# A change to a kernel

A Trainium2 kernel in raw Bass. Each change is traced through the code before it is run; then its result is given, and at the end why.

## The inputs

From the reference program:

~~~python
kernel_name = 'mk_conv_attn_hybrid_d4_conv_nhwc96_849c28'
~~~

The reference program's inputs, by name, type and shape:

~~~text
x: float32 [4, 64, 64, 96]
L0_conv_W_in: float32 [384, 96]
L0_conv_b_in: float32 [384]
L0_conv_s_in: float32 [384, 1]
L0_conv_move0_b: float32 [192]
L0_conv_conv_W: float32 [192, 192, 3, 3]
L0_conv_conv_b: float32 [192]
L0_conv_rp_b0: float32 [192]
L0_conv_prelu_a: float32 [192]
L0_conv_rp_b1: float32 [192]
L0_conv_Wl: float32 [4, 38, 192]
L0_conv_bl: float32 [4, 38]
L0_conv_sl: float32 [4, 38, 1]
L0_conv_Wd: float32 [4, 192, 6]
L0_conv_bd: float32 [4, 192]
L0_conv_sd: float32 [4, 192, 1]
L0_conv_dt_bias: float32 [768]
L0_conv_A_logs: float32 [768, 16]
L0_conv_Ds: float32 [768]
L0_conv_ln_w: float32 [192]
L0_conv_ln_b: float32 [192]
L0_conv_W_out: float32 [96, 192]
L0_conv_b_out: float32 [96]
L0_conv_s_out: float32 [96, 1]
L1_conv_in_proj_w: float32 [768, 192]
L1_conv_conv_w: float32 [384, 1, 3, 3]
L1_conv_conv_b: float32 [384]
L1_conv_x_proj_w: float32 [4, 44, 384]
L1_conv_dt_w: float32 [4, 384, 12]
L1_conv_dt_b: float32 [4, 384]
L1_conv_A_logs: float32 [1536, 16]
L1_conv_Ds: float32 [1536]
L1_conv_out_norm_w: float32 [384]
L1_conv_out_norm_b: float32 [384]
L1_conv_out_proj_w: float32 [192, 384]
L2_attn_w1: float32 [192, 96]
L2_attn_bn1_gamma: float32 [192]
L2_attn_bn1_beta: float32 [192]
L2_attn_bn1_mean: float32 [192]
L2_attn_bn1_var: float32 [192]
L2_attn_r: float32 [192, 192]
L2_attn_i: float32 [192, 192]
L2_attn_rb: float32 [192]
L2_attn_ib: float32 [192]
L2_attn_w2: float32 [96, 192]
L2_attn_bn2_gamma: float32 [96]
L2_attn_bn2_beta: float32 [96]
L2_attn_bn2_mean: float32 [96]
L2_attn_bn2_var: float32 [96]
L2_ffn_W1: float32 [384, 96]
L2_ffn_b1: float32 [384]
L2_ffn_W2: float32 [96, 384]
L2_ffn_b2: float32 [96]
L3_attn_Wqkv: float32 [96, 288]
L3_attn_bqkv: float32 [288]
L3_attn_Wff: float32 [96, 96]
L3_attn_bff: float32 [96]
L3_ffn_W1: float32 [384, 96]
L3_ffn_b1: float32 [384]
L3_ffn_W2: float32 [96, 384]
L3_ffn_b2: float32 [96]
~~~

## The kernel

This version passes the check below. Parts that the changes do not touch are left out, as marked.

~~~python
from contextlib import ExitStack
import concourse.bass as bass
from concourse import mybir
ALU = mybir.AluOpType
ACT = mybir.ActivationFunctionType
AX = mybir.AxisListType.X
F32 = mybir.dt.float32
# ... lines 8 to 14 stand in the diff
LF = HF * WF
BATCHES, GROUPS = 4, 8
class Names:
    def __init__(self, nc, ctx, tag):
        self.nc, self.ctx, self.tag, self.sems = nc, ctx, tag, []
    def sb(self, name, shape, dt=F32):
        return self.ctx.enter_context(self.nc.sbuf_tensor(f"{self.tag}_{name}", shape, dt))
    def ps(self, name, shape=(128, 512), dt=F32):
        return self.ctx.enter_context(self.nc.psum_tensor(f"{self.tag}_{name}", list(shape), dt))
    def sem(self, name):
        self.sems.append(self.ctx.enter_context(self.nc.semaphore(f"{self.tag}_{name}")))
        return self.sems[-1]
    def start(self):
# ... lines 28 to 33 left out
def binarize(nc, w2_in, w1_in, wd_in, cv_in, mean2, mean1, mean6, w2_out, w1_out, wd_out, cv_out):
    n2, n1, nd, ncv = w2_in.shape[2], w1_in.shape[1], wd_in.shape[1], cv_in.shape[1]
    with ExitStack() as ctx:
        t = Names(nc, ctx, "bin")
        w2, w1, wd, cv = t.sb("w2", [96, 2, n2]), t.sb("w1", [96, n1]), t.sb("wd", [12, nd]), t.sb("cv", [96, ncv])
# ... lines 39 to 41 left out
        mean = [t.ps(f"mean{i}") for i in range(2)]
# ... lines 43 to 47 left out
        for c in range(0, nd, 512):
            parts.append((m6, [wd[:, c:c + 512]], [sd[:, c:c + 512]]))
        t.start()
        with nc.Block() as block:
            @block.sync
            def _(sp):
                for dst, src in ((w2, w2_in), (w1, w1_in), (wd, wd_in), (cv, cv_in), (m2, mean2), (m1, mean1), (m6, mean6)):
# ... lines 55 to 61 left out
            def _(pe):
                pe.wait_ge(loaded, START + 112)
                done = 0
                for i, (m, ws, _) in enumerate(parts):
# ... lines 66 to 68 left out
                    for n, w in enumerate(ws):
# ... lines 70 to 73 left out
            def _(dve):
                for i, (m, ws, _) in enumerate(parts):
                    dve.wait_ge(mean_made, START + i + 1)
                    rows, cols = m.shape[0], ws[0].shape[1]
                    for w in ws:
                        nc.vector.tensor_tensor(w, w, mean[i % 2][0:rows, 0:cols], ALU.subtract).then_inc(less_mean, 1)
# ... lines 80 to 89 left out
def conv_branch(nc, x_in, wmix_in, win_in, cv_in, cvo_in, par_in, ident_in, u_out, z_out, sg_out):
    H = W = 64
    L = H * W
    T = 32
    CH = 8
    with ExitStack() as ctx:
        t = Names(nc, ctx, "l0a")
        X = t.sb("X", [128, T, 96])
        ident, wmix, ones = t.sb("ident", [128, 128]), t.sb("wmix", [96, 96]), t.sb("ones", [128, 1])
# ... lines 99 to 101 left out
        par = t.sb("par", [96, 18])
# ... lines 103 to 111 left out
        ps_sum = t.ps("ps_sum")
        psT = [t.ps(f"psT{i}", (96, 4, 128)) for i in range(2)]
        psX = [t.ps(f"psX{i}") for i in range(2)]
        psV = [t.ps(f"psV{i}") for i in range(3)]
        sem = t.sem
# ... lines 117 to 124 left out
        s_in, b_in, move0, conv_b, rp_b0, prelu, rp_b1 = (par[:, a:b] for a, b in
# ... lines 126 to 132 left out
        with nc.Block() as block:
            @block.sync
            def _(sp):
                for dst, src in ((ident, ident_in), (wmix, wmix_in), (win, win_in), (cv, cv_in), (cvo, cvo_in), (par, par_in)):
                    sp.dma_start(dst[:], src).then_inc(weights_loaded, 16)
                with sp.Fori(0, 4) as b:
                    sp.wait_ge(turned, START + b * 8)
                    sp.dma_start(X[:], x_in[b].rearrange("(p j) c -> p j c", j=T)).then_inc(x_loaded, 16)
# ... lines 141 to 158 left out
            def _(pe):
                pe.wait_ge(weights_loaded, START + 96)
                pe.wait_ge(ones_made, START + 1)
                with pe.Fori(0, 4) as b:
                    pe.wait_ge(x_loaded, START + 16 * b + 16)
                    pe.wait_ge(csum_out, START + b)
                    for j in range(T):
                        mm = nc.tensor.matmul(ps_sum[0:96, 0:1], X[:, j, :], ones[:], start=j == 0, stop=j == T - 1)
# ... lines 167 to 169 left out
                    for g in range(8):
                        if g >= 2:
                            pe.wait_ge(xs_made, START + b * 8 + g - 1)
                        for j in range(4):
                            mm = nc.tensor.transpose(psT[g % 2][:, j, :], X[:, 4 * g + j, :], ident[:])
# ... lines 175 to 197 left out
            def _(act):
                act.wait_ge(weights_loaded, START + 96)
                for m in range(2):
                    nc.scalar.activation(cvo[:, m, :], cvo[:, m, :], ACT.Abs, accum_out=conv_scale[:, m:m + 1]).then_inc(setup, 1)
                act.wait_ge(padded, START + 1)
                with act.Fori(0, 4) as b:
                    act.wait_ge(mean_out, START + b + 1)
                    for g in range(8):
# ... lines 206 to 208 left out
                        out = xs[:].rearrange("c (p j) -> c j p", j=T)[:, 4 * g:4 * g + 4, :]
                        nc.scalar.activation(out, psT[g % 2][:], ACT.Sign, bias=negmean[:]).then_inc(xs_made, 1)
                    for i in range(4 * CH):
                        c, m = i // 4, i % 4
                        act.wait_ge(proj_mm, START + b * 32 + i + 1)
                        if m < 2:
                            if i < 2:
                                act.wait_ge(v_made, START + b * 16)
                            nc.scalar.activation(xp[:, m, c * 512:(c + 1) * 512], psX[i % 2][0:96, :], ACT.Identity,
                                                 scale=s_in[:, m:m + 1], bias=b_in[:, m:m + 1]).then_inc(proj_out, 1)
                        else:
                            act.wait_ge(z_stored[c % 2], START + b * 128 + c // 2 * 32)
                            nc.scalar.activation(zt[:, c % 2, m - 2, :], psX[i % 2][0:96, :], ACT.Silu,
                                                 scale=s_in[:, m:m + 1], bias=b_in[:, m:m + 1]).then_inc(proj_out, 1)
                        if m == 3:
# ... lines 224 to 226 left out
                            for h in range(2):
                                nc.scalar.activation(tpad[:, h, 1 + c * 8:9 + c * 8, 1:W + 1],
                                                     xp[:, h, c * 512:(c + 1) * 512].rearrange("p (h w) -> p h w", w=W),
                                                     ACT.Sign, bias=move0[:, h:h + 1]).then_inc(t_made, 1)
                    for i in range(2 * CH + 1):
                        if i < 2 * CH:
# ... lines 233 to 236 left out
                            nc.scalar.activation(tv[:, i % 2, :], psV[i % 3][0:96, :], ACT.Identity,
                                                 scale=conv_scale[:, m:m + 1], bias=conv_bias[:, m:m + 1]).then_inc(tv_made, 1)
                        if i:
# ... lines 240 to 245 left out
                            nc.scalar.activation(u[:, n % 2, :], v[:, n % 2, :], ACT.Silu, bias=rp_b1[:, m:m + 1]).then_inc(u_made, 1)
# ... lines 247 to 249 left out
            def _(dve):
# ... lines 251 to 253 left out
                nc.vector.tensor_tensor(conv_bias[:], conv_b, rp_b0, ALU.add)
                dve.wait_ge(setup, START + 2)
                nc.vector.tensor_scalar(conv_scale[:], conv_scale[:], 1.0 / 1728, None, ALU.mult).then_inc(padded, 1)
                with dve.Fori(0, 4) as b:
# ... lines 258 to 261 left out
                    for i in range(2 * CH):
                        m, c = i // CH, i % CH
                        dve.wait_ge(tv_made, START + b * 16 + i + 1)
                        nc.vector.tensor_scalar(lo[:, i % 2, :], tv[:, i % 2, :], 0.0, prelu[:, m:m + 1],
                                                ALU.min, ALU.mult).then_inc(lo_made, 1)
                        dve.wait_ge(lo_made, START + b * 16 + i + 1)
                        nc.vector.scalar_tensor_tensor(lo[:, i % 2, :], tv[:, i % 2, :], 0.0, lo[:, i % 2, :],
                                                       ALU.max, ALU.add).then_inc(pr_made, 1)
                        dve.wait_ge(pr_made, START + b * 16 + i + 1)
                        if i >= 2:
                            dve.wait_ge(u_made, START + b * 16 + i - 1)
                        nc.vector.tensor_tensor(v[:, i % 2, :], lo[:, i % 2, :], xp[:, m, c * 512:(c + 1) * 512],
                                                ALU.add).then_inc(v_made, 1)
                        if c == CH - 1:
                            dve.wait_ge(sign_made, START + b * 16 + i + 1)
                            for k in range(1, 4):
                                nc.vector.tensor_copy(sg[:, m, k, :].rearrange("p (a b) -> p a b", b=64),
                                                      order(sg[:, m, 0, :], k)).then_inc(variants, 1)
def selective_scan(nc, tag, groups, height, width, halves, u_of, y_of, b_of, c_of, r_of, par, wdt, sel_b, sel_c,
                   ident_d, rdt, scaled):
    L = height * width
    S = K * halves
# ... lines 284 to 292 stand in the diff
        if k % 2:
            t = t.rearrange("p (h w) -> p w h", w=width)
            t = t[:, ::-1, ::-1] if k >= 2 else t
            return t[:, c * C // height:(c + 1) * C // height, :]
        t = t[:, ::-1] if k >= 2 else t
        return t[:, c * C:(c + 1) * C]
    def as_chunk(t, k):
        return t.rearrange("p (w h) -> p w h", h=height) if k % 2 else t
    with ExitStack() as ctx:
        t_ = Names(nc, ctx, tag)
        sb, sem = t_.sb, t_.sem
        selB = sb("selB", [96, N, 128], BF16)
        ident = sb("ident", [128, 128])
        selC = sb("selC", [96, N, 128], BF16)
        u = sb("u", [128, L])
        yacc = sb("yacc", [128, L])
# ... lines 309 to 316 stand in the diff
        xdt = sb("xdt", [128, C])
        sp1 = sb("sp1", [128, C])
        e = sb("e", [128, C])
        w = sb("w", [128, C])
# ... lines 321 to 339 stand in the diff
        x_made = sem("x_made")
        abs_made = sem("abs_made")
        exp_made = sem("exp_made")
        w_made = sem("w_made")
        wm_made = sem("wm_made")
        ln_made = sem("ln_made")
        rest_made = sem("rest_made")
        log_made = sem("log_made")
        minus1_made = sem("minus1_made")
        dt_made = sem("dt_made")
        du_made = sem("du_made")
        b_spread = sem("b_spread")
        c_spread = sem("c_spread")
        a_made = sem("a_made")
        b_made = sem("b_made")
        h_made = sem("h_made")
        c_made = sem("c_made")
        carry_made = sem("carry_made")
        p_made = sem("p_made")
        y_summed = sem("y_summed")
        y_added = sem("y_added")
        def P(what, k=None):
            o = {"alog": 0, "d": K * N, "scale": K * N + K, "bias": K * N + 2 * K, "bias2": K * N + 3 * K}[what]
            n = K * N if what == "alog" else K
            return parm[:, o:o + n] if k is None else parm[:, o + k:o + k + 1]
        t_.start()
        block = ctx.enter_context(nc.Block())
        @block.sync
        def _(sp):
# ... lines 369 to 513 stand in the diff
            def times_b(t, i):
                s = i // N
# ... lines 516 to 533 stand in the diff
                nc.vector.tensor_copy(carry[:, (i // N) % 2, i % N:i % N + 1], h[:, i % HB, C - 1:C]).then_inc(carry_made, 1)
            def add_y(t, s):
                dve.wait_ge(y_summed, START + t * I + (s + 1) * N)
                k, c = s // halves, s % halves
                if s == 0:
                    dve.wait_ge(y_started, START + t + 1)
# ... lines 540 to 574 stand in the diff
    with ExitStack() as ctx:
        t = Names(nc, ctx, "l0b")
        S = t.sb("S", [128, 2, T, 192], BF16)
        w = t.sb("w", [96, 2, 4, 2, M], BF16)
        ident = t.sb("ident", [128, 128], BF16)
        par = t.sb("par", [M, 4, 2])
        xT = t.sb("xT", [96, 2, 2, 2, 512], BF16)
        val = t.sb("val", [M, L])
        rest = t.sb("rest", [M, L])
        parts = t.sb("parts", [M, 3, L], BF16)
        psT = [[t.ps(f"psT{i}{j}", (96, 2, 4, 128), BF16) for j in range(2)] for i in range(2)]
        psM = [t.ps(f"psM{i}") for i in range(2)]
        sem = t.sem
        weights_loaded, s_loaded, turned0, turned1, copied0, copied1 = map(
            sem, ("weights_loaded", "s_loaded", "turned0", "turned1", "copied0", "copied1"))
        rows_mm, val_made, hi_made, rest_made, mid_made, rest2_made, lo_made, stored = map(
            sem, ("rows_mm", "val_made", "hi_made", "rest_made", "mid_made", "rest2_made", "lo_made", "stored"))
# ... lines 592 to 594 left out
        with nc.Block() as block:
            @block.sync
            def _(sp):
                for dst, src in ((w, w_in), (ident, ident_in), (par, par_in)):
                    sp.dma_start(dst[:], src).then_inc(weights_loaded, 16)
                with sp.Fori(0, 2) as q:
                    for k in range(4):
# ... lines 602 to 604 left out
                        for b in range(2):
                            sp.dma_start(S[:, b], sg_in[q * 2 + b, k].rearrange("c l -> (c l)").rearrange(
                                "(p j x) -> p j x", j=T, x=192)).then_inc(s_loaded, 16)
# ... lines 608 to 614 left out
            def _(pe):
                pe.wait_ge(weights_loaded, START + 48)
                with pe.Fori(0, 2) as q:
                    for k in range(4):
                        it = q * 4 + k
                        pe.wait_ge(s_loaded, START + it * 32 + 32)
                        for g in range(G + 1):
                            if g < G:
                                for b in range(2):
                                    pe.wait_ge(copied[b], START + it * G + max(g - 1, 0))
                                    for h in range(2):
                                        for j in range(4):
                                            mm = nc.tensor.transpose(psT[g % 2][b][:, h, j, :],
                                                                     S[:, b, 4 * g + j, h * 96:h * 96 + 96], ident[:])
# ... lines 629 to 640 left out
            def _(act):
                act.wait_ge(weights_loaded, START + 48)
                with act.Fori(0, 2) as q:
                    for k in range(4):
                        it = q * 4 + k
                        for g in range(G + 1):
                            if g < G:
                                act.wait_ge(turned[1], START + it * G + g + 1)
                                act.wait_ge(rows_mm, START + it * G + max(g - 1, 0))
                                nc.scalar.activation(xT[:, g % 2, 1], psT[g % 2][1].rearrange("p h j x -> p h (j x)"),
                                                     ACT.Copy).then_inc(copied[1], 1)
                            if g:
                                n = g - 1
                                act.wait_ge(rows_mm, START + it * G + n + 1)
                                if n == 0:
                                    act.wait_ge(rest_made, START + it)
                                    act.wait_ge(hi_made, START + it)
                                nc.scalar.activation(
                                    val[:].rearrange("m (p j) -> m j p", j=T)[:, 4 * n:4 * n + 4, :],
                                    psM[n % 2][0:M, :].rearrange("m (j p) -> m j p", j=4), ACT.Identity,
                                    scale=par[:, k, 0:1], bias=par[:, k, 1:2]).then_inc(val_made, 1)
                        act.wait_ge(val_made, START + it * G + G)
                        act.wait_ge(stored, START + it * 112)
                        nc.scalar.activation(parts[:, 0, :], val[:], ACT.Copy).then_inc(hi_made, 1)
                        act.wait_ge(rest_made, START + it + 1)
                        nc.scalar.activation(parts[:, 1, :], rest[:], ACT.Copy).then_inc(mid_made, 1)
                        act.wait_ge(rest2_made, START + it + 1)
                        nc.scalar.activation(parts[:, 2, :], rest[:], ACT.Copy).then_inc(lo_made, 1)
            @block.vector
            def _(dve):
                with dve.Fori(0, 2) as q:
                    for k in range(4):
# ... lines 673 to 679 left out
                        nc.vector.tensor_tensor(rest[:], val[:], parts[:, 0, :], ALU.subtract).then_inc(rest_made, 1)
                        dve.wait_ge(rest_made, START + it + 1)
                        dve.wait_ge(mid_made, START + it + 1)
                        nc.vector.tensor_tensor(rest[:], rest[:], parts[:, 1, :], ALU.subtract).then_inc(rest2_made, 1)
def ranks_branch(nc, sd_in, ident_in, r_out):
    T, L = 32, 4096
    with ExitStack() as ctx:
        t = Names(nc, ctx, "l0c")
        D = t.sb("D", [128, 2, 2, T * 6], BF16)
        sgn = t.sb("sgn", [128, 2, T, 12], BF16)
        R = t.sb("R", [12, 2, L], BF16)
        ident = t.sb("ident", [128, 128], BF16)
# ... lines 692 to 697 left out
        with nc.Block() as block:
            @block.sync
            def _(sp):
                sp.dma_start(ident[:], ident_in).then_inc(ident_loaded, 16)
# ... lines 702 to 756 left out
def norm_out(nc, tag, y_in, z_in, x_in, w_in, mean_in, ln_in, sout_in, x_out):
    with ExitStack() as ctx:
# ... lines 759 to 770 left out
        sem = t.sem
# ... lines 772 to 775 left out
        normed, affine, gated, signed, out_mm, scaled, biased, added = map(
            sem, ("normed", "affine", "gated", "signed", "out_mm", "scaled", "biased", "added"))
        CH = 8
        t.start()
        with nc.Block() as block:
# ... lines 781 to 807 left out
            def _(pe):
                pe.wait_ge(weights_loaded, START + 64)
                with pe.Fori(0, 4) as b:
                    for c in range(CH):
# ... lines 812 to 823 left out
                        pe.wait_ge(scaled, START + i)
# ... lines 825 to 829 left out
            def _(act):
# ... lines 831 to 833 left out
                with act.Fori(0, 4) as b:
                    for c in range(CH):
# ... lines 836 to 842 left out
                        nc.scalar.activation(dev[:], psQ[0:96, :], ACT.Sqrt, bias=eps[:]).then_inc(dev_made, 1)
                        for m in range(2):
                            act.wait_ge(normed, START + i * 2 + m + 1)
                            act.wait_ge(gated, START + i * 2)
                            nc.scalar.activation(ya[:, m, :], yn[:, m, :], ACT.Identity, scale=ln[:, m:m + 1],
                                                 bias=ln[:, 2 + m:3 + m]).then_inc(affine, 1)
# ... lines 849 to 853 left out
            def _(dve):
                nc.vector.memset(eps[:], 1e-5).then_inc(eps_made, 1)
                dve.wait_ge(weights_loaded, START + 64)
                with dve.Fori(0, 4) as b:
                    for c in range(CH):
# ... lines 859 to 861 left out
                        for m in range(2):
                            nc.vector.tensor_tensor(yc[:, m, :], y[:, c % 2, m, :], psM[0:96, :], ALU.subtract).then_inc(centred, 1)
# ... lines 864 to 867 left out
                        for m in range(2):
                            dve.wait_ge(centred, START + i * 2 + m + 1)
                            nc.vector.tensor_tensor(yn[:, m, :], yc[:, m, :], rstd[:], ALU.mult).then_inc(normed, 1)
# ... lines 871 to 881 left out
def dft_rows(nc, x_in, table_in, f_out):
    with ExitStack() as ctx:
        t = Names(nc, ctx, "l1a")
        X, F = t.sb("X", [64, 2, 6144]), t.sb("F", [128, 2, 6144])
        table = t.sb("table", [64, 128])
        ps = [t.ps(f"ps{i}") for i in range(4)]
# ... lines 888 to 934 left out
def gated_branch(nc, f_in, table_in, win_in, cpar_in, wx_in, u_out, z_out, b_out, r_out):
    M = 44
    CP, NP = 8 * WF, 8
    with ExitStack() as ctx:
        t = Names(nc, ctx, "l1b")
        F = t.sb("F", [128, 32, 96])
# ... lines 941 to 954 left out
        sem = t.sem
        weights_loaded, f_loaded, cols_mm, x1_made, proj_mm, pad_made, z_made, z_stored0, z_stored1 = map(
            sem, ("weights_loaded", "f_loaded", "cols_mm", "x1_made", "proj_mm", "pad_made", "z_made", "z_stored0", "z_stored1"))
        tap_done, u_made, u_stored, rows_mm, val_made, hi_made, rest_made, mid_made, rest2_made, lo_made, stored, cleared = map(
# ... lines 959 to 971 left out
        with nc.Block() as block:
# ... lines 973 to 1038 left out
            def _(act):
                act.wait_ge(cleared, START + 1)
                with act.Fori(0, 4) as b:
                    for g in range(16):
# ... lines 1043 to 1045 left out
                        for r in range(2):
                            ins = nc.scalar.activation(x1[:, r, 4 * g * WF:(4 * g + 4) * WF].rearrange("c (j w) -> c j w", w=WF),
# ... lines 1048 to 1111 left out
def gated_end(nc, y_in, z_in, mean_in, ln_in, wo_in, table_in, g_out):
    CH, W = 6, LF // 6
    with ExitStack() as ctx:
# ... lines 1115 to 1127 left out
        sem = t.sem
# ... lines 1129 to 1133 left out
        with nc.Block() as block:
# ... lines 1135 to 1181 left out
            def _(act):
# ... lines 1183 to 1185 left out
                with act.Fori(0, 4) as b:
                    for c in range(CH):
# ... lines 1188 to 1195 left out
                        for m in range(3):
                            act.wait_ge(normed, START + i * 3 + m + 1)
                            act.wait_ge(gated, START + i * 3)
                            nc.scalar.activation(ya[:, m, :], yn[:, m, :], ACT.Identity, scale=ln[:, m, 0:1],
                                                 bias=ln[:, m, 1:2]).then_inc(affine, 1)
# ... lines 1201 to 1243 left out
        ps = [t.ps(f"ps{i}") for i in range(4)]
        sem = t.sem
# ... lines 1246 to 1319 left out
def fft_in(nc, x_in, w_in, bn_in, ident_in, h_out):
    H = 192
# ... lines 1322 to 1324 left out
        ident, w, bn = t.sb("ident", [128, 128]), t.sb("w", [96, H]), t.sb("bn", [128, 4, H])
# ... lines 1326 to 1330 left out
        weights_loaded, var_made, gain_made, zT_made, h_mm, scaled, shifted, h_made = map(
            t.sem, ("weights_loaded", "var_made", "gain_made", "zT_made", "h_mm", "scaled", "shifted", "h_made"))
# ... lines 1333 to 1407 left out
def fft_first(nc, h_in, table_in, a_out):
    C = 192
    with ExitStack() as ctx:
        t = Names(nc, ctx, "l2b")
        h, A, table = t.sb("h", [64, 64, C]), t.sb("A", [128, 64, C]), t.sb("table", [64, 64, 128])
        ps = [t.ps(f"ps{i}", (128, 2, C)) for i in range(4)]
# ... lines 1414 to 1452 left out
def fft_middle(nc, a_in, m_in, coef_in, table_in, w2_in, d_out):
    C = 192
    with ExitStack() as ctx:
        t = Names(nc, ctx, "l2c")
        A = t.sb("A", [128, 2, 16, C])
# ... lines 1458 to 1466 left out
        psC, psW = [t.ps(f"psC{i}", (96, 2, 2, 128)) for i in range(2)], [t.ps(f"psW{i}", (128, 2, 96)) for i in range(2)]
        weights_loaded, a_loaded0, a_loaded1, x_mm, t1_made, t2_made, t3_made, t4_made, s_made, c_mm, c_made, w_mm, d_made, stored = map(
            t.sem, ("weights_loaded", "a_loaded0", "a_loaded1", "x_mm", "t1_made", "t2_made", "t3_made", "t4_made", "s_made", "c_mm",
                    "c_made", "w_mm", "d_made", "stored"))
        a_loaded = (a_loaded0, a_loaded1)
        I = 32
# ... lines 1473 to 1569 left out
        ps = [t.ps(f"ps{i}") for i in range(4)]
        weights_loaded, eps_made, dev_made, gain_made, d_loaded, x_loaded, inv_mm, scaled, shifted, added, stored = map(
            t.sem, ("weights_loaded", "eps_made", "dev_made", "gain_made", "d_loaded", "x_loaded", "inv_mm", "scaled", "shifted",
                    "added", "stored"))
# ... lines 1574 to 1638 left out
        ident = t.sb("ident", [128, 128])
# ... lines 1640 to 1647 left out
        psT, psH, psY = t.ps("psT", (96, 4, 128)), [t.ps(f"psH{i}") for i in range(3)], t.ps("psY", (128, 4, 96))
        weights_loaded, rounded, widened, zT_made, h_mm, h1_made, h2_made, h_made, y_mm, y1_made, y2_made, added = map(
            t.sem, ("weights_loaded", "rounded", "widened", "zT_made", "h_mm", "h1_made", "h2_made", "h_made", "y_mm", "y1_made",
                    "y2_made", "added"))
# ... lines 1652 to 1746 left out
        ident, wq, wkv, wff = t.sb("ident", [128, 128]), t.sb("wq", [96, 96]), t.sb("wkv", [96, 192]), t.sb("wff", [96, 96])
# ... lines 1748 to 1849 left out
def hybrid(nc, a, y):
# ... lines 1851 to 1853 left out
    L = 4096
# ... lines 1855 to 1899 left out
def halves(x, n=96):
# ... lines 1901 to 1933 left out
def consts():
    C={}
# ... lines 1936 to 1966 left out
def consts1():
    C={}
# ... lines 1969 to 2003 left out
def consts23():
    C={}
# ... lines 2006 to 2035 left out
~~~

## The check

Each version is built for the chip and then run in the instruction-level simulator with its race detector on. The run must end, and the outputs must be finite and agree with the reference within bounds. A version can fail by a data race, a semaphore race, a deadlock, NaN or inf, wrong values, a read of memory that it has not written, or a refusal by the build. The simulator fills memory that was never written with NaN and refuses most reads of bytes that still belong to an earlier tile.

## Change 1, to the kernel above

~~~diff
--- before.py
+++ after.py
@@ -8,7 +8,7 @@
 BF16 = mybir.dt.bfloat16
 FP16 = mybir.dt.float16
 FP8 = mybir.dt.float8e5
-START = 1
+START = 20
 K, N = 4, 16
 R2 = 12
 HF, WF = 64, 33
@@ -284,9 +284,11 @@
     I = S * N
     C = L // halves
     BANKS = ((0, 512), (512, C))
-    HB = 3
+    AB, BB, HB, CB = 4, 4, 4, 4
     PB = 4
     LAG = 3
+    T = 3 * groups
+    PROJECT, ABS, EXP, ADD1, SUB1, LN, REST, LOG, DT, DU, TAKE = 3, 5, 6, 7, 8, 9, 10, 11, 13, 14, 8
     two = c_of is not None
     per_load = 16 * (3 if two else 2)
     def chunk(t, k, c):
@@ -309,8 +311,10 @@
         parm = sb("parm", [128, par.shape[-1]])
         wd = sb("wd", [R2, K, 128], rdt)
         A = sb("A", [128, K, N])
+        A_next = sb("A_next", [128, K, N])
         dsum = sb("dsum", [128, 1])
         bias = sb("bias", [128, K])
+        scale = sb("scale", [128, K])
         Bt = sb("Bt", [96, 2, C], BF16)
         Ct = sb("Ct", [96, 2, C], BF16) if two else Bt
         rt = sb("rt", [R2, 2, C], rdt)
@@ -321,19 +325,22 @@
         minus1 = sb("minus1", [128, 1])
         dt = sb("dt", [128, 2, C])
         du = sb("du", [128, 2, C])
-        a = sb("a", [128, 2, C])
-        b = sb("b", [128, 2, C])
+        a = sb("a", [128, AB, C])
+        b = sb("b", [128, BB, C])
         h = sb("h", [128, HB, C])
-        c_ = sb("c", [128, 2, C])
+        c_ = sb("c", [128, CB, C])
         p = sb("p", [128, PB, C])
         carry = sb("carry", [128, 2, N])
-        psB, psC, psY, psD = (t_.ps(n, (128, 1024)) for n in ("psB", "psC", "psY", "psD"))
+        psB, psC, psY0, psY1 = (t_.ps(n, (128, 1024)) for n in ("psB", "psC", "psY0", "psY1"))
+        psY = (psY0, psY1)
         sel_loaded = sem("sel_loaded")
-        unit_loaded = sem("unit_loaded")
+        params_loaded = sem("params_loaded")
+        u_loaded = sem("u_loaded")
         step_loaded = [sem("step_loaded0"), sem("step_loaded1")]
         params_made = sem("params_made")
         a_bounded = sem("a_bounded")
         a_exp = sem("a_exp")
+        a_placed = sem("a_placed")
         y_stored = sem("y_stored")
         y_started = sem("y_started")
         dt_mm = sem("dt_mm")
@@ -369,145 +376,214 @@
             sp.dma_start(selB[:], sel_b).then_inc(sel_loaded, 16)
             sp.dma_start(ident[:], ident_d).then_inc(sel_loaded, 16)
             sp.dma_start(selC[:], sel_c).then_inc(sel_loaded, 16)
-            with sp.Fori(0, groups) as g:
+            def load_step(g, s):
+                k, c = s // halves, s % halves
+                x = slice(c * C, (c + 1) * C)
+                sp.dma_start(Bt[:, s % 2, :], b_of(g, k)[:, x]).then_inc(step_loaded[s % 2], 16)
+                if two:
+                    sp.dma_start(Ct[:, s % 2, :], c_of(g, k)[:, x]).then_inc(step_loaded[s % 2], 16)
+                sp.dma_start(rt[:, s % 2, :], r_of(g, k)[:, x]).then_inc(step_loaded[s % 2], 16)
+            def load_params(j):
+                sp.dma_start(parm[:], par[j]).then_inc(params_loaded, 16)
+                sp.dma_start(wd[:], wdt[j]).then_inc(params_loaded, 16)
+            def load_u(g, j):
+                for n, (s, z) in enumerate(((0, 64), (64, 128))):
+                    sp.dma_start(u[s:z, :], u_of(g, j, n)).then_inc(u_loaded, 16)
+            def tile(g, j, nxt):
+                t = g * 3 + j
+                for s in range(S):
+                    ahead = (g, s + 2) if s + 2 < S else (nxt[0], s + 2 - S) if nxt else None
+                    if ahead:
+                        sp.wait_ge(b_spread, START + t * I + (s + 1) * N)
+                        sp.wait_ge(c_spread, START + t * I + (s + 1) * N)
+                        load_step(*ahead)
+                    if s == S - 2 and nxt:
+                        sp.wait_ge(x_made, START + t * S + S)
+                        load_params(nxt[1])
+                        sp.wait_ge(du_made, START + t * S + S)
+                        load_u(*nxt)
+                sp.wait_ge(y_added, START + t * S + S)
+                for n, (s, z) in enumerate(((0, 64), (64, 128))):
+                    sp.dma_start(y_of(g, j, n), yacc[s:z, :]).then_inc(y_stored, 16)
+            load_params(0)
+            load_step(0, 0)
+            load_u(0, 0)
+            load_step(0, 1)
+            with sp.Fori(0, groups - 1) as g:
                 for j in range(3):
-                    t = g * 3 + j
-                    sp.wait_ge(y_added, START + t * S)
-                    for n, (s, z) in enumerate(((0, 64), (64, 128))):
-                        sp.dma_start(u[s:z, :], u_of(g, j, n)).then_inc(unit_loaded, 16)
-                    sp.dma_start(parm[:], par[j]).then_inc(unit_loaded, 16)
-                    sp.dma_start(wd[:], wdt[j]).then_inc(unit_loaded, 16)
-                    for s in range(S):
-                        k, c = s // halves, s % halves
-                        if s >= 2:
-                            sp.wait_ge(c_spread, START + t * I + (s - 1) * N)
-                            sp.wait_ge(b_spread, START + t * I + (s - 1) * N)
-                        x = slice(c * C, (c + 1) * C)
-                        sp.dma_start(Bt[:, s % 2, :], b_of(g, k)[:, x]).then_inc(step_loaded[s % 2], 16)
-                        if two:
-                            sp.dma_start(Ct[:, s % 2, :], c_of(g, k)[:, x]).then_inc(step_loaded[s % 2], 16)
-                        sp.dma_start(rt[:, s % 2, :], r_of(g, k)[:, x]).then_inc(step_loaded[s % 2], 16)
-                    sp.wait_ge(y_added, START + (t + 1) * S)
-                    for n, (s, z) in enumerate(((0, 64), (64, 128))):
-                        sp.dma_start(y_of(g, j, n), yacc[s:z, :]).then_inc(y_stored, 16)
-            sp.wait_ge(y_stored, START + 32 * 3 * groups)
+                    tile(g, j, (g, j + 1) if j < 2 else (g + 1, 0))
+            for j in range(3):
+                tile(groups - 1, j, (groups - 1, j + 1) if j < 2 else None)
+            sp.wait_ge(y_stored, START + 32 * T)
         @block.tensor
         def _(pe):
             pe.wait_ge(sel_loaded, START + 48)
             def step_size(t, s):
                 pe.wait_ge(step_loaded[s % 2], START + per_load * (t * (S // 2) + s // 2 + 1))
                 if s == 0:
-                    pe.wait_ge(unit_loaded, START + 64 * (t + 1))
-                pe.wait_ge(x_made, START + t * S + s)
+                    pe.wait_ge(params_loaded, START + 32 * (t + 1))
+                pe.wait_ge(b_made, START + (t * S + s - 1) * N + PROJECT + 1)
                 for x, y in BANKS:
-                    mm = nc.tensor.matmul(psD[:, x:y], wd[:, s // halves, :], rt[:, s % 2, x:y],
-                                          start=True, stop=True)
+                    mm = nc.tensor.matmul(psB[:, x:y], wd[:, s // halves, :], rt[:, s % 2, x:y], start=True, stop=True)
                 mm.then_inc(dt_mm, 1)
             def spread(t, i):
                 s, n = i // N, i % N
                 pe.wait_ge(b_made, START + t * I + i)
+                if n == PROJECT + 1:
+                    pe.wait_ge(x_made, START + t * S + s + 2)
+                if i == 0:
+                    pe.wait_ge(x_made, START + t * S + 1)
+                    pe.wait_ge(step_loaded[0], START + per_load * (t * (S // 2) + 1))
                 for x, y in BANKS:
-                    mm = nc.tensor.matmul(psB[:, x:y], selB[:, n, :], Bt[:, s % 2, x:y],
-                                          start=True, stop=True)
+                    mm = nc.tensor.matmul(psB[:, x:y], selB[:, n, :], Bt[:, s % 2, x:y], start=True, stop=True)
                 mm.then_inc(b_spread, 1)
                 pe.wait_ge(c_made, START + t * I + i)
                 for x, y in BANKS:
-                    mm = nc.tensor.matmul(psC[:, x:y], selC[:, n, :], Ct[:, s % 2, x:y],
-                                          start=True, stop=True)
+                    mm = nc.tensor.matmul(psC[:, x:y], selC[:, n, :], Ct[:, s % 2, x:y], start=True, stop=True)
                 mm.then_inc(c_spread, 1)
             def add_state(t, i):
                 s, n = i // N, i % N
                 if n == 0:
-                    pe.wait_ge(y_added, START + t * S + s)
+                    pe.wait_ge(y_added, START + t * S + s - 1)
                 pe.wait_ge(p_made, START + t * I + i + 1)
                 for x, y in BANKS:
-                    mm = nc.tensor.matmul(psY[:, x:y], ident[:], p[:, i % PB, x:y],
+                    mm = nc.tensor.matmul(psY[s % 2][:, x:y], ident[:], p[:, i % PB, x:y],
                                           start=(n == 0), stop=(n == N - 1))
                 mm.then_inc(y_summed, 1)
-            with pe.Fori(0, 3 * groups) as t:
-                step_size(t, 0)
-                for i in range(I + LAG):
+            def tile(t, last):
+                for i in range(LAG, I + LAG):
                     if i < I:
                         spread(t, i)
-                        if i % N == 4 and i // N + 1 < S:
-                            step_size(t, i // N + 1)
-                    if i >= LAG:
-                        add_state(t, i - LAG)
+                    elif not last:
+                        spread(t + 1, i - I)
+                    add_state(t, i - LAG)
+                    if i < I and i % N == PROJECT:
+                        s = i // N
+                        if s + 1 < S:
+                            step_size(t, s + 1)
+                        elif not last:
+                            step_size(t + 1, 0)
+            step_size(0, 0)
+            for i in range(LAG):
+                spread(0, i)
+            with pe.Fori(0, T - 1) as t:
+                tile(t, False)
+            tile(T - 1, True)
         @block.scalar
         def _(act):
             nc.scalar.preload_act_table_set("natural_log_exp_and_others")
-            def softplus(t, s):
-                act.wait_ge(x_made, START + t * S + s + 1)
-                act.wait_ge(log_made, START + t * S + s)
-                nc.scalar.activation(sp1[:], xdt[:], ACT.Abs).then_inc(abs_made, 1)
-                act.wait_ge(abs_made, START + t * S + s + 1)
+            act.wait_ge(minus1_made, START + 1)
+            def project(t, s):
+                act.wait_ge(dt_mm, START + t * S + s + 1)
                 act.wait_ge(dt_made, START + t * S + s)
-                nc.scalar.activation(e[:], sp1[:], ACT.Exp, scale=-1.0).then_inc(exp_made, 1)
-                act.wait_ge(exp_made, START + t * S + s + 1)
-                nc.scalar.activation(w[:], e[:], ACT.Identity, bias=1.0).then_inc(w_made, 1)
-                act.wait_ge(w_made, START + t * S + s + 1)
-                nc.scalar.activation(sp1[:], w[:], ACT.Identity, bias=minus1[:]).then_inc(wm_made, 1)
-                nc.scalar.activation(w[:], w[:], ACT.Ln).then_inc(ln_made, 1)
-            act.wait_ge(minus1_made, START + 1)
-            with act.Fori(0, 3 * groups) as t:
+                if s == 0:
+                    act.wait_ge(params_made, START + t + 1)
+                k = s // halves
+                nc.scalar.activation(xdt[:], psB[:, 0:C], ACT.Identity, bias=bias[:, k:k + 1],
+                                     scale=scale[:, k:k + 1] if scaled else 1.0).then_inc(x_made, 1)
+            def softplus(t, s, part):
+                i = t * S + s
+                if part == ABS:
+                    act.wait_ge(x_made, START + i + 1)
+                    act.wait_ge(log_made, START + i)
+                    nc.scalar.activation(sp1[:], xdt[:], ACT.Abs).then_inc(abs_made, 1)
+                elif part == EXP:
+                    act.wait_ge(abs_made, START + i + 1)
+                    act.wait_ge(dt_made, START + i)
+                    nc.scalar.activation(e[:], sp1[:], ACT.Exp, scale=-1.0).then_inc(exp_made, 1)
+                elif part == ADD1:
+                    act.wait_ge(exp_made, START + i + 1)
+                    nc.scalar.activation(w[:], e[:], ACT.Identity, bias=1.0).then_inc(w_made, 1)
+                elif part == SUB1:
+                    act.wait_ge(w_made, START + i + 1)
+                    nc.scalar.activation(sp1[:], w[:], ACT.Identity, bias=minus1[:]).then_inc(wm_made, 1)
+                elif part == LN:
+                    act.wait_ge(wm_made, START + i + 1)
+                    nc.scalar.activation(w[:], w[:], ACT.Ln).then_inc(ln_made, 1)
+            def exp_a(t):
                 act.wait_ge(a_bounded, START + t + 1)
-                nc.scalar.activation(A[:], A[:], ACT.Exp).then_inc(a_exp, 1)
-                softplus(t, 0)
-                act.wait_ge(params_made, START + t + 1)
+                nc.scalar.activation(A_next[:], A_next[:], ACT.Exp).then_inc(a_exp, 1)
+            def tile(t, last):
+                act.wait_ge(a_exp, START + t + 1)
+                act.wait_ge(a_made, START + t * I)
+                nc.scalar.activation(A[:], A_next[:], ACT.Copy, scale=-1.0).then_inc(a_placed, 1)
+                act.wait_ge(a_placed, START + t + 1)
                 for i in range(I):
                     s, n = i // N, i % N
+                    nxt = (t, s + 1) if s + 1 < S else None if last else (t + 1, 0)
                     if n == 0:
                         act.wait_ge(dt_made, START + t * S + s + 1)
-                    if i >= 2:
-                        act.wait_ge(h_made, START + t * I + i - 1)
-                    nc.scalar.activation(a[:, i % 2, :], dt[:, s % 2, :], ACT.Exp,
+                    act.wait_ge(h_made, START + t * I + i - AB + 1)
+                    nc.scalar.activation(a[:, i % AB, :], dt[:, s % 2, :], ACT.Exp,
                                          scale=A[:, s // halves, n:n + 1]).then_inc(a_made, 1)
+                    if n == PROJECT + 1 and nxt:
+                        project(*nxt)
                     act.wait_ge(c_spread, START + t * I + i + 1)
-                    if i >= 2:
-                        act.wait_ge(p_made, START + t * I + i - 1)
-                    nc.scalar.activation(c_[:, i % 2, :], psC[:, 0:C], ACT.Copy).then_inc(c_made, 1)
-                    if n == 6 and s + 1 < S:
-                        softplus(t, s + 1)
+                    act.wait_ge(p_made, START + t * I + i - CB + 1)
+                    nc.scalar.activation(c_[:, i % CB, :], psC[:, 0:C], ACT.Copy).then_inc(c_made, 1)
+                    if n in (ABS, EXP, ADD1, SUB1, LN) and nxt:
+                        softplus(*nxt, n)
+                    if i == 12:
+                        act.wait_ge(y_stored, START + 32 * t)
+                        act.wait_ge(y_added, START + t * S)
+                        act.wait_ge(u_loaded, START + 32 * (t + 1))
+                        nc.scalar.activation(yacc[:], u[:], ACT.Copy, scale=dsum[:]).then_inc(y_started, 1)
+                    if s == S - 1 and n == 12 and not last:
+                        exp_a(t + 1)
+            exp_a(0)
+            project(0, 0)
+            for part in (ABS, EXP, ADD1, SUB1, LN):
+                softplus(0, 0, part)
+            with act.Fori(0, T - 1) as t:
+                tile(t, False)
+            tile(T - 1, True)
         @block.gpsimd
         def _(pool):
             nc.gpsimd.memset(minus1[:], -1.0).then_inc(minus1_made, 1)
-            def log1p(t, s):
-                pool.wait_ge(wm_made, START + t * S + s + 1)
-                nc.gpsimd.tensor_tensor(e[:], e[:], sp1[:], ALU.subtract).then_inc(rest_made, 1)
-                pool.wait_ge(rest_made, START + t * S + s + 1)
-                pool.wait_ge(ln_made, START + t * S + s + 1)
-                nc.gpsimd.tensor_tensor(e[:], e[:], w[:], ALU.add).then_inc(log_made, 1)
-            with pool.Fori(0, 3 * groups) as t:
-                log1p(t, 0)
+            def log1p(t, s, part):
+                if part == REST:
+                    pool.wait_ge(wm_made, START + t * S + s + 1)
+                    nc.gpsimd.tensor_tensor(e[:], e[:], sp1[:], ALU.subtract).then_inc(rest_made, 1)
+                else:
+                    pool.wait_ge(rest_made, START + t * S + s + 1)
+                    pool.wait_ge(ln_made, START + t * S + s + 1)
+                    nc.gpsimd.tensor_tensor(e[:], e[:], w[:], ALU.add).then_inc(log_made, 1)
+            def tile(t, last):
                 for i in range(I):
-                    if i % N == 8 and i // N + 1 < S:
-                        log1p(t, i // N + 1)
+                    s, n = i // N, i % N
+                    nxt = (t, s + 1) if s + 1 < S else None if last else (t + 1, 0)
                     pool.wait_ge(h_made, START + t * I + i + 1)
                     pool.wait_ge(c_made, START + t * I + i + 1)
-                    if i >= PB:
-                        pool.wait_ge(y_summed, START + t * I + i - PB + 1)
-                    nc.gpsimd.tensor_tensor(p[:, i % PB, :], h[:, i % HB, :], c_[:, i % 2, :], ALU.mult).then_inc(p_made, 1)
+                    pool.wait_ge(y_summed, START + t * I + i - PB + 1)
+                    nc.gpsimd.tensor_tensor(p[:, i % PB, :], h[:, i % HB, :], c_[:, i % CB, :], ALU.mult).then_inc(p_made, 1)
+                    if n in (REST, LOG) and nxt:
+                        log1p(*nxt, n)
+            log1p(0, 0, REST)
+            log1p(0, 0, LOG)
+            with pool.Fori(0, T - 1) as t:
+                tile(t, False)
+            tile(T - 1, True)
         @block.vector
         def _(dve):
-            def project(t, s):
-                dve.wait_ge(dt_mm, START + t * S + s + 1)
-                if s:
-                    dve.wait_ge(abs_made, START + t * S + s)
-                    dve.wait_ge(dt_made, START + t * S + s)
-                k = s // halves
-                if scaled:
-                    ins = nc.vector.tensor_scalar(xdt[:], psD[:, 0:C], P("scale", k), bias[:, k:k + 1],
-                                                  ALU.mult, ALU.add)
-                else:
-                    ins = nc.vector.tensor_scalar(xdt[:], psD[:, 0:C], bias[:, k:k + 1], None, ALU.add)
-                ins.then_inc(x_made, 1)
-            def step_sizes(t, s):
+            def params(t):
+                dve.wait_ge(params_loaded, START + 32 * (t + 1))
+                dve.wait_ge(a_placed, START + t)
+                dve.wait_ge(x_made, START + t * S)
+                dve.wait_ge(y_started, START + t)
+                nc.vector.tensor_scalar(A_next[:], P("alog").rearrange("p (k n) -> p k n", n=N), 80.0, None, ALU.min).then_inc(a_bounded, 1)
+                nc.vector.tensor_reduce(dsum[:], P("d"), mybir.AxisListType.X, ALU.add)
+                nc.vector.tensor_copy(scale[:], P("scale"))
+                nc.vector.tensor_tensor(bias[:], P("bias"), P("bias2"), ALU.add).then_inc(params_made, 1)
+            def make_dt(t, s):
                 dve.wait_ge(log_made, START + t * S + s + 1)
                 dve.wait_ge(x_made, START + t * S + s + 1)
-                if s >= 2:
-                    dve.wait_ge(a_made, START + t * I + (s - 1) * N)
+                dve.wait_ge(a_made, START + (t * S + s - 1) * N)
+                dve.wait_ge(b_made, START + (t * S + s - 1) * N)
                 nc.vector.scalar_tensor_tensor(dt[:, s % 2, :], xdt[:], 0.0, e[:], ALU.max, ALU.add).then_inc(dt_made, 1)
+            def make_du(t, s):
                 dve.wait_ge(dt_made, START + t * S + s + 1)
+                if s == 0:
+                    dve.wait_ge(u_loaded, START + 32 * (t + 1))
                 k, c = s // halves, s % halves
                 nc.vector.tensor_tensor(as_chunk(du[:, s % 2, :], k), as_chunk(dt[:, s % 2, :], k),
                                         chunk(u[:], k, c), ALU.mult).then_inc(du_made, 1)
@@ -516,18 +592,16 @@
                 if i % N == 0:
                     dve.wait_ge(du_made, START + t * S + s + 1)
                 dve.wait_ge(b_spread, START + t * I + i + 1)
-                if i >= 2:
-                    dve.wait_ge(h_made, START + t * I + i - 1)
-                nc.vector.tensor_tensor(b[:, i % 2, :], du[:, s % 2, :], psB[:, 0:C], ALU.mult).then_inc(b_made, 1)
+                dve.wait_ge(h_made, START + t * I + i - BB + 1)
+                nc.vector.tensor_tensor(b[:, i % BB, :], du[:, s % 2, :], psB[:, 0:C], ALU.mult).then_inc(b_made, 1)
             def scan(t, i):
                 s, n = i // N, i % N
                 dve.wait_ge(b_made, START + t * I + i + 1)
                 dve.wait_ge(a_made, START + t * I + i + 1)
-                if i >= HB:
-                    dve.wait_ge(p_made, START + t * I + i - HB + 1)
-                    dve.wait_ge(carry_made, START + t * I + i - HB + 1)
+                dve.wait_ge(p_made, START + t * I + i - HB + 1)
+                dve.wait_ge(carry_made, START + t * I + i - HB + 1)
                 first = s % halves == 0
-                nc.vector.tensor_tensor_scan(h[:, i % HB, :], a[:, i % 2, :], b[:, i % 2, :],
+                nc.vector.tensor_tensor_scan(h[:, i % HB, :], a[:, i % AB, :], b[:, i % BB, :],
                                              0.0 if first else carry[:, (s - 1) % 2, n:n + 1], ALU.mult, ALU.add).then_inc(h_made, 1)
             def keep_carry(t, i):
                 dve.wait_ge(h_made, START + t * I + i + 1)
@@ -540,35 +614,40 @@
                 else:
                     dve.wait_ge(y_added, START + t * S + s)
                 v = chunk(yacc[:], k, c)
-                nc.vector.tensor_tensor(v, as_chunk(psY[:, 0:C], k), v, ALU.add).then_inc(y_added, 1)
-            with dve.Fori(0, 3 * groups) as t:
-                dve.wait_ge(unit_loaded, START + 64 * (t + 1))
-                nc.vector.tensor_scalar(A[:], P("alog").rearrange("p (k n) -> p k n", n=N), 80.0, None, ALU.min).then_inc(a_bounded, 1)
-                dve.wait_ge(a_exp, START + t + 1)
-                nc.vector.tensor_scalar(A[:], A[:], -1.0, None, ALU.mult)
-                nc.vector.tensor_reduce(dsum[:], P("d"), mybir.AxisListType.X, ALU.add)
-                nc.vector.tensor_tensor(bias[:], P("bias"), P("bias2"), ALU.add).then_inc(params_made, 1)
-                dve.wait_ge(params_made, START + t + 1)
-                project(t, 0)
-                dve.wait_ge(y_stored, START + 32 * t)
-                nc.vector.tensor_scalar(yacc[:], u[:], dsum[:], None, ALU.mult).then_inc(y_started, 1)
-                step_sizes(t, 0)
-                times_b(t, 0)
+                nc.vector.tensor_tensor(v, as_chunk(psY[s % 2][:, 0:C], k), v, ALU.add).then_inc(y_added, 1)
+            def tile(t, last):
                 for i in range(I):
                     s, n = i // N, i % N
-                    if i + 1 < I:
-                        if n == N - 1:
-                            step_sizes(t, s + 1)
+                    nxt = (t, s + 1) if s + 1 < S else None if last else (t + 1, 0)
+                    if n == PROJECT:
+                        scan(t, i)
                         times_b(t, i + 1)
-                    scan(t, i)
+                    else:
+                        if i + 1 < I:
+                            times_b(t, i + 1)
+                        elif not last:
+                            times_b(t + 1, 0)
+                        scan(t, i)
                     if i:
                         keep_carry(t, i - 1)
-                    if n == LAG - 1 and s:
+                    if n == TAKE and s:
                         add_y(t, s - 1)
-                    if n == 5 and s + 1 < S:
-                        project(t, s + 1)
+                    if nxt:
+                        if n == 1 and s == S - 1:
+                            params(t + 1)
+                        if n == DT:
+                            make_dt(*nxt)
+                        if n == DU:
+                            make_du(*nxt)
                 keep_carry(t, I - 1)
                 add_y(t, S - 1)
+            params(0)
+            make_dt(0, 0)
+            make_du(0, 0)
+            times_b(0, 0)
+            with dve.Fori(0, T - 1) as t:
+                tile(t, False)
+            tile(T - 1, True)
 def rows_branch(nc, sg_in, w_in, par_in, ident_in, b3_out, c3_out, sd_out):
     T, L = 32, 4096
     M = 76
~~~

### Trace

1. The diff in order.
   - `START` goes from 1 to 20, which touches every stage.
   - Rings: `a`, `b`, `h` and `c_` become 4 deep. `T` and the schedule slots `PROJECT`=3, `ABS`=5 up to `DU`=14, and `TAKE`=8 are new.
   - `A_next` and `scale` are added. `psD` goes; `psY` becomes `psY0`/`psY1`.
   - `unit_loaded` splits into `params_loaded` and `u_loaded`; `a_placed` is new.
   - sync: loads run ahead across tiles.
   - tensor: step-size matmuls go to `psB`; spreads of the next tile run in this one; the last tile is peeled.
   - scalar: takes `project`, the `yacc` start and the negation into `A`; softplus is cut into parts.
   - gpsimd: `log1p` is cut into parts. vector: `params`, `make_dt` and `make_du` are spread over the tile.

2. Space. With `C`=1024, the five 4-slot fp32 rings take 5·16384=81920 bytes. `u` and `yacc` take 32768; `xdt`, `sp1`, `e`, `w` 16384; `dt`, `du` 16384. `selB`, `selC`, `ident` take 8704. `Bt`, `Ct` and `rt` are at most 16384, and the small ones a few KiB. The total is about 173 KiB, well below the 208 KiB that the Trainium skill's SBUF page gives as usable. PSUM holds four tensors of 4096 bytes, 8 banks, as before.

3. Does `START`=20 cover the negative offsets? `make_dt(0, 0)` waits `b_made` ≥ 20-16=4. `step_size(0, 0)` waits ≥ 20-16+4=8. Ring waits go down to 20-3=17. All are nonnegative and met at the start.

4. `psB` is now shared. Start: `step_size(0, 0)` writes it and `dt_mm` becomes 21. `project(0, 0)` reads it and `x_made` becomes 21. `spread(0, 0)` waits `x_made` ≥ 21, so its write follows that read. At i=3 the PE spreads 3, then `step_size(0, 1)` waits `b_made` ≥ 20+0+4=24, which is `times_b(0, 3)` having read `psB`. Spread 4 has n=`PROJECT + 1` and waits `x_made` ≥ 20+0+0+2=22, the read by `project(0, 1)`. Each writer of `psB` follows its reader, with one engine in the bank at a time.

5. Does that handshake cycle? ACT at n=4 makes `a` slot 0 after `h_made` ≥ 21, then projects, then waits `c_spread`. DVE at n=3 scans before `times_b(t, 4)`, so h of 3 does not wait for spread 4. Of the PE's work the project needs only `dt_mm`, issued before spread 4. No cycle in a middle step.

6. `psY`. Step s writes `psY[s % 2]` after `y_added` ≥ START+t·S+s-1, so step s-2 has been added. `add_y(t, s - 1)` at n=8 waits `y_summed` for s·N, issued by the PE at i=s·N+2. This closes.

7. Loads. At s, SP waits `b_spread` and `c_spread` ≥ START+t·I+(s+1)·N before refilling slot s%2. The `rt` read of that step is an earlier PE matmul, and matmuls complete in program order by the skill's TensorE page. `load_params` waits `x_made` START+t·S+S, behind `params_made` and `dt_mm`, so `parm` and `wd` are free. `load_u` waits the last `du_made`. The other reader of `u`, the `yacc` copy, is ordered by `y_started` in `add_y(t, 0)` on the DVE queue, before that `make_du`. The full 32 counts are consumed before the next pair is issued.

8. Does a load starve its user? `step_size(t+1, 0)` is at PE i=(S-1)·16+3. It needs the load issued after (S-1)·N spreads and params behind `project(t, S-1)`, made at step S-2, n=4. Both come earlier.

9. Params. `params(t+1)` at s=S-1, n=1 waits `a_placed` t+1, `x_made` (t+1)·S and `y_started` t+1, covering the readers of `A_next`, `bias`, `scale` and `dsum`. `exp_a(t+1)` at n=12 follows `a_bounded`. `A` is rewritten after `a_made` ≥ START+t·I. The `dsum` reader on ACT has already passed `params_made` in `project(t, 0)`.

10. Softplus. `Abs` waits `log_made` of the previous step. `Exp` waits `dt_made`, after which `e` is free. `Ln` rewrites `w` after `wm_made`. Pool REST at n=10 needs `wm_made` from ACT n=8; LOG at n=11 needs `ln_made` from n=9; `make_dt` at n=13 needs `log_made`. Each producer is at an earlier slot.

11. Rings. `a` and `b` of i wait `h_made` of i-4; `c_` waits `p_made` of i-4; `h` waits `p_made` and `carry_made` of i-4; `p` waits `y_summed` of i-4. `dt` slot s%2 is rewritten when `a_made` covers steps to s-2, `du` likewise by `b_made`. Closed.

12. Operands. ACT reads `psB` and `psC` from PSUM and GpSimd touches only SBUF. `ACT.Copy` with `scale=dsum[:]` is new; the Trainium skill says scale may be a per-partition pointer and states no bar on Copy.

13. The last trip of the step 4 handshake. In `tile(T - 1, True)` the PE reaches i=(S-1)·16+4, so s=S-1 and n=4. The printed guard is only `if n == PROJECT + 1:`, followed by `pe.wait_ge(x_made, START + t * S + s + 2)`. With t=T-1 this is START+(T-1)·S+S-1+2 = START+T·S+1. How many increments exist?

14. `x_made` is incremented only in `project`. `project(0, 0)` gives 1. Each of the T-1 looped tiles gives S, since `nxt` exists at every s. The last tile has `nxt` None at s=S-1 and gives S-1. The sum is 1+(T-1)·S+S-1 = T·S. For S=16, T=24 that is 384, value 404, while the wait asks for 405. In looped tiles the same wait at s=S-1 is met by `project(t+1, 0)`; in the last tile nothing stands for it.

15. Could the base be higher than `START`? The body of `start` is left out, but passing waits such as `pe.wait_ge(ones_made, START + 1)` for one memset fix the base at `START`. So the PE stops before spread (S-1)·16+4. ACT then stops at `c_spread` and DVE at `b_spread`; `y_added` never reaches T·S and SP never stores the last tile.

16. Weighing. Ring reuse, shared `psB`, parameter reloads and cross-tile loads show no earlier race. The Copy with a pointer scale is a small open risk of a refusal. The unmet `x_made` count is certain on every schedule, at the last step of the last tile of the first scan. The forecast is a hang.

Verdict before the run: it deadlocks (chance of passing: 3 in 100).

### Result

The version deadlocked.

~~~text
DeadlockException: Deadlock detected!
simulate(): machine quiescent with 13 timeline(s) still parked — deadlock:
  Core 0: PE waits for DVE, DVE waits for PE.
  The program has branches, so an instruction said to be still to come may never run.
  Core 0: PE is stuck at I-7624 (Matmult, kernel.py:438): l0s_b_made (Sem180) is 277 and must be >= 278. DVE I-16510 (TensorTensor, kernel.py:596) adds 1 on each pass of its loop, and DVE is stuck in that loop at I-19917; 510 more instructions would add to it.
  Core 0: DVE is stuck at I-19917 (EventSemaphore, just before kernel.py:617): l0s_y_summed (Sem185) is 275 and must be >= 276. PE I-4524 (Matmult, kernel.py:450) adds 1 on each pass of its loop, and PE is stuck in that loop at I-7624; 511 more instructions would add to it.
  Core 0: SP is stuck at I-4038 (DMACopy, kernel.py:407): l0s_y_added (Sem186) is 35 and must be >= 36. DVE I-16832 (TensorTensor, kernel.py:617) adds 1 on each pass of its loop, and DVE is stuck in that loop at I-19917; 31 more instructions would add to it.
  Core 0: ACT is stuck at I-10081 (EventSemaphore, just before kernel.py:523): l0s_c_spread (Sem1
~~~

## Why change 1 failed

Another version passed the same check. Against the failing version (the hunks that bear on the fault; 2 others are left out):

~~~diff
--- before.py
+++ after.py
@@ -426,10 +427,10 @@
                 for x, y in BANKS:
                     mm = nc.tensor.matmul(psB[:, x:y], wd[:, s // halves, :], rt[:, s % 2, x:y], start=True, stop=True)
                 mm.then_inc(dt_mm, 1)
-            def spread(t, i):
+            def spread(t, i, last=False):
                 s, n = i // N, i % N
                 pe.wait_ge(b_made, START + t * I + i)
-                if n == PROJECT + 1:
+                if n == PROJECT + 1 and not (last and s == S - 1):
                     pe.wait_ge(x_made, START + t * S + s + 2)
                 if i == 0:
                     pe.wait_ge(x_made, START + t * S + 1)
@@ -453,7 +454,7 @@
             def tile(t, last):
                 for i in range(LAG, I + LAG):
                     if i < I:
-                        spread(t, i)
+                        spread(t, i, last)
                     elif not last:
                         spread(t + 1, i - I)
                     add_state(t, i - LAG)
@@ -615,8 +616,8 @@
                     dve.wait_ge(y_added, START + t * S + s)
                 v = chunk(yacc[:], k, c)
                 nc.vector.tensor_tensor(v, as_chunk(psY[s % 2][:, 0:C], k), v, ALU.add).then_inc(y_added, 1)
-            def tile(t, last):
-                for i in range(I):
+            def items(t, start, stop, first=False, last=False):
+                for i in range(start, stop):
                     s, n = i // N, i % N
                     nxt = (t, s + 1) if s + 1 < S else None if last else (t + 1, 0)
                     if n == PROJECT:
@@ -632,6 +633,8 @@
                         keep_carry(t, i - 1)
                     if n == TAKE and s:
                         add_y(t, s - 1)
+                    elif n == TAKE and not first:
+                        add_y(t - 1, S - 1)
                     if nxt:
                         if n == 1 and s == S - 1:
                             params(t + 1)
@@ -639,15 +642,19 @@
                             make_dt(*nxt)
                         if n == DU:
                             make_du(*nxt)
-                keep_carry(t, I - 1)
-                add_y(t, S - 1)
+                if stop == I:
+                    keep_carry(t, I - 1)
+            EARLY = TAKE + 1
             params(0)
             make_dt(0, 0)
             make_du(0, 0)
             times_b(0, 0)
+            items(0, 0, EARLY, first=True)
             with dve.Fori(0, T - 1) as t:
-                tile(t, False)
-            tile(T - 1, True)
+                items(t, EARLY, I)
+                items(t + 1, 0, EARLY)
+            items(T - 1, EARLY, I, last=True)
+            add_y(T - 1, S - 1)
 def rows_branch(nc, sg_in, w_in, par_in, ident_in, b3_out, c3_out, sd_out):
     T, L = 32, 4096
     M = 76
~~~

The message's numbers place the stop at the end of the first tile. With `START = 20`, 276 is START+256, so I=256 and S=16.

DVE has run `times_b(t + 1, 0)`, so `b_made` is 20+257=277. It then enters `add_y(t, S - 1)` after the loop and waits for `y_summed` 276. The 256th `y_summed` comes from `add_state(t, 255)`. PE issues that at i=258, behind `spread(t + 1, i - I)`, which is `spread(1, 2)`. That spread waits `b_made` ≥ START+256+2=278. The missing increment is `times_b(1, 1)`, which DVE issues only in the next tile, after `add_y`. Each therefore waits for work queued behind the other's wait.

The repair splits the vector loop into `items`. It runs `add_y(t - 1, S - 1)` at `TAKE` of the next tile, after nine more `times_b`. Only the last tile ends with a direct `add_y`, where no next-tile spread precedes `add_state`. This is a cure.

The deciding rule comes from the code and the message: an in-order queue cannot pass its own unmet wait. A chip would hang too, since the skill pages give the Vector queue as strict FIFO and matmuls in program order.

The trace in hindsight. It reached the outcome by a wrong cause. Steps 13 to 15 decided it.

Step 6, "This closes", is false. It tests only the adds at n=8; the one after the loop needs `y_summed` 276 while PE is held at `b_made` 278.

Step 15, "So the PE stops before spread (S-1)·16+4", is false. PE stops in tile 0 before `spread(1, 2)`, and `y_added` stands at 35 there.

Step 16's "The forecast is a hang" rests on a fault that was never reached.

The count in steps 13 and 14 recounts correctly: T·S increments against T·S+1 asked. That second fault is real by the code, not run. The passing version removes it with `not (last and s == S - 1)`.

T=24 is a guess, as `groups` for this call is not printed. The `Copy` doubt is settled for build and simulator.

To carry over. When one engine's loop is software-pipelined across an outer tile, write both engines' issue order at the first tile boundary, including calls after the inner loop. Check that no wait there needs an increment that the other engine has queued behind a wait on this engine's own later work.
